# A change to a kernel

A Trainium2 kernel in Tile for eight cores. Each change is traced through the code before it is run; then its result is given, and at the end why.

## The inputs

From the reference program:

~~~python
kernel_name = 'mk_sandwich_d1_jaxref_r8_d1d55c'
~~~

The reference program's inputs, by name, type and shape, before any split over the cores:

~~~text
L0_attn_x: bfloat16 [4, 1024, 128]
L0_attn_W_dq: bfloat16 [128, 32]
L0_attn_W_uq: bfloat16 [32, 128]
L0_attn_W_dkv: bfloat16 [128, 32]
L0_attn_W_uk: bfloat16 [32, 128]
L0_attn_W_uv: bfloat16 [32, 128]
L0_attn_W_o: bfloat16 [128, 128]
L0_ffn_wqkv: bfloat16 [2, 128, 1536]
L0_ffn_q_scale: bfloat16 [2, 64]
L0_ffn_k_scale: bfloat16 [2, 64]
L0_ffn_wo: bfloat16 [2, 512, 128]
L0_ffn_ln_g: bfloat16 [2, 128]
L0_ffn_ln_b: bfloat16 [2, 128]
L0_ffn_w1: bfloat16 [2, 128, 682]
L0_ffn_b1: bfloat16 [2, 682]
L0_ffn_w2: bfloat16 [2, 341, 128]
L0_ffn_b2: bfloat16 [2, 128]
~~~

## The kernel

This version passes the check below.

~~~python
import ml_dtypes
import numpy as np
import concourse.bass as bass
from concourse import mybir
BF = mybir.dt.bfloat16
F32 = mybir.dt.float32
ACT = mybir.ActivationFunctionType
ALU = mybir.AluOpType
S = 1024
T = 580
BASE1 = 448
NEG = -1e30
CHUNKS = [(0, 256), (256, 324)]
def input_shard_spec():
    return {
        "L0_attn_x": (("core_a", "core_b"), None, None),
        "L0_attn_W_uq": (None, "hbm"),
        "L0_attn_W_uk": (None, "hbm"),
        "L0_attn_W_uv": (None, "hbm"),
    }
def _tables():
    D = 64
    half_idx = np.arange(0, D, 2, dtype=np.float64)
    inv = 1.0 / 10000.0 ** (half_idx / D)
    base = (half_idx + 0.4 * D) / (1.4 * D)
    out = np.zeros((2, 4, 128, T), np.float64)
    for h in range(2):
        t = np.arange(T) + h * BASE1
        f = inv[:, None] * t[None, :]
        power = (t - 512) / 32.0
        sc = base[:, None] ** power[None, :]
        c, s = np.cos(f), np.sin(f)
        cq = np.concatenate([c * sc, c * sc], 0)
        sq = np.concatenate([-s * sc, s * sc], 0)
        ck = np.concatenate([c / sc, c / sc], 0)
        sk = np.concatenate([-s / sc, s / sc], 0)
        for i, a in enumerate((cq, sq, ck, sk)):
            out[h, i] = np.concatenate([a, a], 0)
    return out.astype(ml_dtypes.bfloat16)
def _consts():
    ident = np.eye(128)
    r = np.arange(64)[:, None]
    q = np.arange(64)[None, :]
    cur = np.where(q >= r, 0.0, NEG)
    prev = np.where(r >= q, 0.0, NEG)
    none = np.full((64, 64), NEG)
    ev, od, ev0 = np.concatenate([cur, prev]), np.concatenate([prev, cur]), np.concatenate([cur, none])
    rep = lambda m: np.tile(m[:, None, :], (1, 4, 1)).reshape(128, 256)
    mask = np.concatenate([rep(ev), rep(od)], 1)
    mask0 = np.concatenate([rep(ev0), rep(od)], 1)
    k = np.arange(128)[:, None]
    tri = np.where(k <= np.arange(128)[None, :], 1.0, 0.0)
    selg = np.zeros((128, 256))
    selg[:64, 14] = 1
    selg[64:, 15] = 1
    etop = np.zeros((128, 128))
    etop[:64, :64] = np.eye(64)
    ebot = ident - etop
    onesp = np.zeros((128, 4, 32))
    for a in range(4):
        onesp[:, a, 8 * a:8 * a + 8] = 1
    c = np.concatenate([ident, tri, onesp.reshape(128, 128), np.zeros((128, 128)), etop, ebot, np.ones((128, 128)), mask, mask0, selg], 1)
    selb = np.zeros((128, 8, 128))
    for t in range(8):
        selb[2 * t, t, :64] = 1
        selb[2 * t + 1, t, 64:] = 1
    return c.astype(ml_dtypes.bfloat16), selb.reshape(128, 1024).astype(ml_dtypes.bfloat16)
def kernel(tc, ins, outs):
    nc = tc.nc
    out = outs[0]
    g = {k.replace("L0_attn_", "a_").replace("L0_ffn_", "f_"): v for k, v in ins.items()}
    PE, DVE, AC, PL, SP = nc.tensor, nc.vector, nc.scalar, nc.gpsimd, nc.sync
    mm = PE.matmul
    pid = nc.partition_id()
    half = pid % 2
    tab_np = _tables()
    cst_np, selb_np = _consts()
    tab_d = nc.inline_tensor(tab_np, name="ropetab")
    cst_d = nc.inline_tensor(cst_np, name="cst")
    selb_d = nc.inline_tensor(selb_np, name="selbt")
    x = g["a_x"]
    BLK = [(b * 128, min(128, T - b * 128)) for b in range(5)]
    import contextlib
    st = contextlib.ExitStack()
    with st:
        cp = st.enter_context(tc.sbuf_pool(name="const", bufs=1))
        wk = st.enter_context(tc.sbuf_pool(name="work", bufs=3))
        sm = st.enter_context(tc.sbuf_pool(name="small", bufs=4))
        def ct(shape, name, dt=BF):
            return cp.tile(shape, dt, name=name)
        st1 = contextlib.ExitStack()
        p1 = st1.enter_context(tc.sbuf_pool(name="attn", bufs=1))
        def ct1(shape, name, dt=BF):
            return p1.tile(shape, dt, name=name)
        xall = ct1([128, 8, 128], "xall")
        SP.dma_start(out=xall[:, 0:4, :], in_=x[0, 0:512, :].rearrange("(b p) c -> p b c", p=128))
        wd = ct1([128, 64], "wd")
        AC.dma_start(out=wd[:, 0:32], in_=g["a_W_dq"][:, :])
        AC.dma_start(out=wd[:, 32:64], in_=g["a_W_dkv"][:, :])
        cst = ct([128, cst_np.shape[1]], "cst")
        SP.dma_start(out=cst[:, 0:512], in_=cst_d[:, 0:512])
        wu = ct1([64, 64], "wu")
        AC.dma_start(out=wu[0:32, :], in_=g["a_W_uq"][:, :])
        AC.dma_start(out=wu[32:64, :], in_=g["a_W_uk"][:, :])
        wuv = ct1([64, 64], "wuv")
        AC.dma_start(out=wuv[32:64, :], in_=g["a_W_uv"][:, :])
        SP.dma_start(out=xall[:, 4:8, :], in_=x[0, 512:1024, :].rearrange("(b p) c -> p b c", p=128))
        cs_ = lambda i: cst[:, 128 * i:128 * i + 128]
        ident, tri, zer, etop, ebot, ones = cs_(0), cs_(1), cs_(3), cs_(4), cs_(5), cs_(6)
        onesp = cs_(2).rearrange("p (t c) -> p t c", c=32)
        tri2 = tri.unsqueeze(1).to_broadcast([128, 2, 128])
        maskA, mask0, selg = cst[:, 896:1408], cst[:, 1408:1920], cst[:, 1920:2176]
        eps = ct([128, 1], "eps", F32)
        DVE.memset(eps[:], 1e-5)
        zf = ct([128, 512], "zf")
        DVE.memset(zf[:], 0)
        wup = ct1([64, 2, 128], "wup")
        DVE.memset(wup[:], 0)
        VP = ct1([128, 8, 8, 32], "VP")
        PL.memset(VP[:, 0:4], 0)
        PL.memset(VP[:, 4:8], 0)
        for p0 in (0, 32):
            w_ = wu[p0:p0 + 32, :].rearrange("p (a j d) -> p a j d", a=2, d=8)
            A_ = wup[p0:p0 + 32, 0, :].rearrange("p (j s) -> p j s", s=32)
            B_ = wup[p0:p0 + 32, 1, :].rearrange("p (j s) -> p j s", s=32)
            DVE.tensor_copy(out=A_[:, :, 0:8], in_=w_[:, 0, :, :])
            DVE.tensor_copy(out=B_[:, 2:4, 0:8], in_=w_[:, 1, 0:2, :])
            DVE.tensor_copy(out=B_[:, 0:2, 0:8], in_=w_[:, 1, 2:4, :])
        def rstd_of(mv, n, m=128):
            r = sm.tile([128, 8], F32, name="rstd")
            AC.activation(out=r[0:m, 0:n], in_=mv[0:m, 0:n, 1], func=ACT.Ln, bias=eps[0:m, :])
            AC.activation(out=r[0:m, 0:n], in_=r[0:m, 0:n], func=ACT.Exp, scale=-0.5)
            return r
        def stats(src, mv, i, m):
            bs = sm.tile([128, 6], F32, name="bnst")
            DVE.bn_stats(out=bs[0:m, :], in_=src)
            DVE.bn_aggr(out=mv[0:m, i, :], in_=bs[0:m, :])
        def lnorm_block(src, m, dst, mv, r, i):
            DVE.tensor_scalar(out=dst, in0=src, scalar1=mv[0:m, i, 0:1], scalar2=r[0:m, i:i + 1], op0=ALU.subtract, op1=ALU.mult)
        AC.preload_act_table_set("natural_log_exp_and_others")
        SL = 1028
        QT = ct1([128, 2, S], "QT")
        KT = ct1([128, 2, S], "KT")
        every = ct([64, 8, SL], "every")
        OT = ct([64, SL], "OT")
        xnT = ct1([128, S], "xnT")
        cT = ct1([64, S], "cT")
        DVE.memset(OT[:, S:SL], 0)
        def load_rest():
            L = {}
            L["xown"] = xown = ct([128, 5, 128], "xown")
            SP.dma_start(out=xown[:, 0:4, :], in_=x[0, bass.ds(half * BASE1, 512), :].rearrange("(b p) c -> p b c", p=128))
            SP.dma_start(out=xown[0:64, 4, :], in_=x[0, bass.ds(half * BASE1 + 512, 64), :])
            SP.dma_start(out=xown[64:68, 4, :], in_=x[0, 576:580, :])
            L["woa"] = woa = ct([64, 2, 128], "woa")
            SP.dma_start(out=woa[:], in_=g["a_W_o"][:, :].rearrange("(r p) c -> p r c", p=64))
            SP.dma_start(out=cst[:, 512:2176], in_=cst_d[:, 512:2176])
            L["selb"] = ct([128, 1024], "selb")
            SP.dma_start(out=L["selb"][:], in_=selb_d[:, :])
            qk4 = ct([4, 64], "qk4")
            SP.dma_start(out=qk4[0:2, :], in_=g["f_q_scale"][:, :])
            SP.dma_start(out=qk4[2:4, :], in_=g["f_k_scale"][:, :])
            vec6 = ct([6, 128], "vec6")
            SP.dma_start(out=vec6[0:2, :], in_=g["f_ln_g"][:, :])
            SP.dma_start(out=vec6[2:4, :], in_=g["f_ln_b"][:, :])
            SP.dma_start(out=vec6[4:6, :], in_=g["f_b2"][:, :])
            b1r = ct([2, 682], "b1r")
            SP.dma_start(out=b1r[:], in_=g["f_b1"][:, :])
            tabs = ct([128, 4, T], "tabs")
            SP.dma_start(out=tabs[:], in_=tab_d[bass.ds(half, 1), :, :, :].rearrange("o k p t -> p (o k) t"))
            for nm, shp in (("wq", [128, 1536]), ("wsw", [128, 16, 2, 32]), ("wo", [128, 4, 128]), ("w1", [128, 682]), ("w2", [114, 3, 128])):
                L[nm] = [ct(shp, f"{nm}{l}") for l in range(2)]
            for l in range(2):
                SP.dma_start(out=L["wq"][l][:], in_=g["f_wqkv"][l, :, :])
                wv_ = L["wq"][l][:, 0:1024].rearrange("p (h two d) -> p h two d", two=2, d=32)
                PL.tensor_copy(out=L["wsw"][l][:, :, 0, :], in_=wv_[:, :, 1, :])
                PL.tensor_copy(out=L["wsw"][l][:, :, 1, :], in_=wv_[:, :, 0, :])
                SP.dma_start(out=L["wo"][l][:], in_=g["f_wo"][l, :, :].rearrange("(c p) n -> p c n", p=128))
                SP.dma_start(out=L["w1"][l][:], in_=g["f_w1"][l, :, :])
                SP.dma_start(out=L["w2"][l][0:114, 0:2, :], in_=g["f_w2"][l, 0:228, :].rearrange("(c p) n -> p c n", p=114))
                SP.dma_start(out=L["w2"][l][0:113, 2, :], in_=g["f_w2"][l, 228:341, :])
                SP.dma_start(out=L["w2"][l][113:114, 2, :], in_=g["f_b2"][l:l + 1, :])
            svd = ct([4, 2, 2, 64], "svd")
            for r in range(2):
                DVE.tensor_copy(out=svd[:, 0, r, :], in_=qk4[:])
                DVE.tensor_copy(out=svd[:, 1, r, 0:32], in_=qk4[:, 32:64])
                DVE.tensor_copy(out=svd[:, 1, r, 32:64], in_=qk4[:, 0:32])
            vp = pgt([128, 64])
            mm(vp[:, 0:4], lhsT=svd[:, 0, :, :].rearrange("p r d -> p (r d)"), rhs=ident[0:4, 0:4], start=True, stop=True)
            mm(vp[:, 4:8], lhsT=svd[:, 1, :, :].rearrange("p r d -> p (r d)"), rhs=ident[0:4, 0:4], start=True, stop=True)
            mm(vp[:, 8:14], lhsT=vec6[:], rhs=ident[0:6, 0:6], start=True, stop=True)
            i = 14
            for h2 in range(2):
                for (o_, n_) in HC:
                    mm(vp[0:n_, i:i + 2], lhsT=b1r[:, 341 * h2 + o_:341 * h2 + o_ + n_], rhs=ident[0:2, 0:2], start=True, stop=True)
                    i += 2
            vt_ = ct([128, 32], "vecT", F32)
            DVE.tensor_copy(out=vt_[:, 0:14], in_=vp[:, 0:14])
            DVE.tensor_copy(out=vt_[0:113, 14:26], in_=vp[0:113, 14:26])
            DVE.tensor_copy(out=vt_[96:114, 14:18], in_=vp[96:114, 14:18])
            DVE.tensor_copy(out=vt_[96:114, 20:24], in_=vp[96:114, 20:24])
            L["col"] = lambda i: vt_[:, i:i + 1]
            L["tabl"] = [ct([128, 4, T], "tabl0"), tabs]
            for l in range(2):
                for i, c_ in enumerate((l, 4 + l, 2 + l, 6 + l)):
                    DVE.tensor_scalar(out=L["tabl"][l][:, i, :], in0=tabs[:, i, :], scalar1=vt_[:, c_:c_ + 1], scalar2=None, op0=ALU.mult)
            return L
        HC = [(0, 114), (114, 114), (228, 113)]
        cc_ctx = []
        with tc.psum_pool(name="ps1", bufs=1) as ps1:
            def spt(shape=[128, 2, 512], dt=F32):
                return ps1.tile(shape, dt, name="sp", bufs=3)
            def pgt(shape=[128, 512], dt=F32):
                return ps1.tile(shape, dt, name="pg", bufs=1)
            def stats4(hb):
                mv = sm.tile([128, 4, 2], F32, name="mv1")
                for b in range(4):
                    stats(xall[:, 4 * hb + b, :], mv, b, 128)
                return mv, rstd_of(mv, 4)
            def norm4(hb, mv, r):
                xn = p1.tile([128, 4, 128], BF, name="xn", bufs=2)
                for b in range(4):
                    lnorm_block(xall[:, 4 * hb + b, :], 128, xn[:, b, :], mv, r, b)
                return xn
            def vcopy(hb, vp_):
                for a in range(2):
                    for j in range(4):
                        DVE.tensor_copy(out=VP[:, 4 * hb:4 * hb + 4, 4 * a + j, 8 * j:8 * j + 8], in_=vp_[:, :, 32 * a + 8 * j:32 * a + 8 * j + 8])
            def vmm(hb, vp_):
                for b in range(4):
                    mm(vp_[:, b, :], lhsT=cT[32:64, 512 * hb + 128 * b:512 * hb + 128 * b + 128], rhs=wuv[32:64, :], start=True, stop=True)
            def side1():
                cs = slice(512, 1024)
                mv, r = stats4(1)
                yield
                xn = norm4(1, mv, r)
                yield
                tp = pgt([128, 512], BF)
                for b in range(4):
                    PE.transpose(tp[:, 128 * b:128 * b + 128], xn[:, b, :], ident)
                DVE.tensor_copy(out=xnT[:, cs], in_=tp[:])
                yield
                cps = pgt([64, 512])
                mm(cps[:], lhsT=wd[:], rhs=xnT[:, cs], start=True, stop=True)
                DVE.tensor_copy(out=cT[:, cs], in_=cps[:])
                yield
                for ab in range(2):
                    for p0, dst in ((0, QT), (32, KT)):
                        pp = pgt()
                        mm(pp[:], lhsT=wup[p0:p0 + 32, ab, :], rhs=cT[p0:p0 + 32, cs], start=True, stop=True)
                        DVE.tensor_copy(out=dst[:, ab, cs], in_=pp[:])
                        yield
                vp_ = pgt([128, 4, 64])
                vmm(1, vp_)
                vcopy(1, vp_)
                yield
            def attn1(qc, od, side):
                units = []
                nkb = 4 * (qc + 1)
                for kb in range(nkb):
                    q0 = max(0, 128 * kb - 512 * qc)
                    n = 512 - q0
                    if n > 256:
                        for j in range(4):
                            units.append((kb, [(0, 0, 0, j), (1, 0, 1, j)], n, q0))
                    else:
                        for r in (0, 2):
                            units.append((kb, [(0, 0, 0, r), (1, 0, 0, r + 1), (0, 1, 1, (r + 2) % 4), (1, 1, 1, (r + 3) % 4)], n, q0))
                sps, pts = {}, {}
                def do_s(i):
                    kb, hs, n, q0 = units[i]
                    sp = spt()
                    if True:
                        for bk, jj, ab, j in hs:
                            rt = (j + 2 * ab) % 4
                            rr = slice(32 * rt, 32 * rt + 32)
                            mm(sp[:, bk, jj * n:jj * n + n], lhsT=KT[rr, ab, 128 * kb:128 * kb + 128], rhs=QT[rr, ab, 512 * qc + q0:512 * qc + 512], start=True, stop=True, tile_position=(32 * rt, 0))
                    nj = len(hs) // 2
                    nn = n * nj
                    pt = p1.tile([128, 2, 512], BF, name="pt", bufs=4)
                    AC.activation(out=pt[:, :, 0:nn], in_=sp[:, :, 0:nn], func=ACT.Exp, scale=float(1.0 / np.sqrt(8.0)))
                    if kb >= 4 * qc:
                        for jj in range(nj):
                            v = pt[:, :, jj * n:jj * n + 128]
                            DVE.tensor_tensor(out=v, in0=v, in1=tri2, op=ALU.mult)
                    pts[i] = pt
                def do_pv(i):
                    kb, hs, n, q0 = units[i]
                    pt = pts.pop(i)
                    seen = set()
                    for bk, jj, ab, j in hs:
                        fl = dict(start=(i == 0), stop=(i == len(units) - 1 and (len(hs) == 2 or bk == 1)))
                        rhs = pt[:, bk, jj * n:jj * n + n]
                        mm(od[32 * ab:32 * ab + 32, q0:512], lhsT=VP[:, kb, 4 * ab + j, :], rhs=rhs, tile_position=(0, 32 * ab), **fl)
                        mm(od[64 + 32 * ab:96 + 32 * ab, q0:512], lhsT=onesp[:, j, :], rhs=rhs, tile_position=(0, 64 + 32 * ab), **fl)
                    if i < len(units) - 1:
                        mm(od[0:32, 384:512], lhsT=zf[:, 0:32], rhs=zf[:, 0:128], start=False, stop=False, skip_group_check=True, tile_position=(0, 0))
                N = len(units)
                for i in range(min(3, N)):
                    do_s(i)
                for i in range(N):
                    do_pv(i)
                    if i + 3 < N:
                        do_s(i + 3)
                    if side is not None:
                        next(side, None)
            def norm_out(qc, od):
                ld = p1.tile([64, 512], F32, name="ld", bufs=2)
                AC.activation(out=ld[:], in_=od[64:128, :], func=ACT.Ln)
                AC.activation(out=ld[:], in_=ld[:], func=ACT.Exp, scale=-1.0)
                DVE.tensor_tensor(out=OT[:, 512 * qc:512 * qc + 512], in0=od[0:64, :], in1=ld[:], op=ALU.mult)
            with tc.manual_schedule(engines={mybir.EngineType.PE}):
                wf = ps1.tile([128, 512], F32, name="od", bufs=1)
                def fill(k, n=512):
                    for _ in range(k):
                        mm(wf[:, 0:n], lhsT=zf[:, 0:128], rhs=zf[:, 0:n], start=True, stop=True)
                mv, r = stats4(0)
                xn = norm4(0, mv, r)
                tp = spt([128, 512], BF)
                cs = slice(0, 512)
                fill(13)
                for b in range(4):
                    PE.transpose(tp[:, 128 * b:128 * b + 128], xn[:, b, :], ident)
                    fill(1, 256)
                DVE.tensor_copy(out=xnT[:, cs], in_=tp[:])
                fill(2)
                cps = spt([64, 512])
                mm(cps[:], lhsT=wd[:], rhs=xnT[:, cs], start=True, stop=True)
                DVE.tensor_copy(out=cT[:, cs], in_=cps[:])
                fill(3)
                for ab in range(2):
                    for p0, dst in ((0, QT), (32, KT)):
                        pp = spt([128, 512])
                        mm(pp[:], lhsT=wup[p0:p0 + 32, ab, :], rhs=cT[p0:p0 + 32, cs], start=True, stop=True)
                        e = DVE.tensor_copy if p0 == 0 else AC.copy
                        e(out=dst[:, ab, cs], in_=pp[:])
                    fill(2)
                vp_ = pgt([128, 4, 64])
                vmm(0, vp_)
                vcopy(0, vp_)
                fill(2)
                od0 = ps1.tile([128, 512], F32, name="od", bufs=1)
                attn1(0, od0, side1())
                norm_out(0, od0)
                L = load_rest()
                od1 = pgt()
                attn1(1, od1, None)
                norm_out(1, od1)
        with tc.collective(replica_groups=[list(range(8))], shared_outs=[every[:]], sems=2) as cc:
            i0 = cc.remote_dma_broadcast_einops(every[:, :, 0:512], OT[:, 0:512], remote_sem=cc.sems[0], repeat="R p f -> S p R f")
            i1 = cc.remote_dma_broadcast_einops(every[:, :, 512:SL], OT[:, 512:SL], remote_sem=cc.sems[1], repeat="R p f -> S p R f")
            cc.wait_inc(cc.sems[0], i0, acquire=[every[:, :, 0:512]])
            cc.wait_inc(cc.sems[1], i1, acquire=[every[:, :, 512:SL]])
        st1.close()
        p2 = st.enter_context(tc.sbuf_pool(name="layers", bufs=1))
        def ct2(shape, name, dt=BF):
            return p2.tile(shape, dt, name=name)
        xown, woa, selb, b2r, col = L["xown"], L["woa"], L["selb"], None, L["col"]
        wq, wsw, wo, w1, w2, tabl = (L[k] for k in ("wq", "wsw", "wo", "w1", "w2", "tabl"))
        lng = lambda l: col(8 + l)
        lnb = lambda l: col(10 + l)
        b2c = lambda l: col(12 + l)
        b1 = lambda l, i, n: col(14 + 2 * i + l)[0:n, :]
        ps = st.enter_context(tc.psum_pool(name="ps2", bufs=1))
        def pst(shape, dt=F32, name="mm", bufs=5):
            return ps.tile(shape, dt, name=name, bufs=bufs)
        XS = [ct2([128, 64 + T + 2], f"XS{l}") for l in range(2)]
        kT = [ct2([128, 4, 64 + T], f"kT{l}") for l in range(2)]
        qT = [ct2([128, 4, T], f"qT{l}") for l in range(2)]
        VO = [ct2([128, 5, 512], f"VO{l}") for l in range(2)]
        VE = [ct2([128, 6, 512], f"VE{l}") for l in range(2)]
        OTn = [ct2([128, 4, 1 + T], f"OTn{l}") for l in range(2)]
        hT2 = [ct2([128, T], f"hT2{l}") for l in range(2)]
        uT = [ct2([114, 3, T], f"uT{l}") for l in range(2)]
        z1 = ct2([128, 5, 128], "z1", F32)
        for l in range(2):
            PL.memset(XS[l][:, 0:65], 0)
            PL.memset(XS[l][:, 64 + T:66 + T], 0)
            PL.memset(kT[l][:, :, 0:64], 0)
            PL.memset(OTn[l][:, :, 0:1], 0)
            PL.memset(VE[l][64:128, 0, :], 0)
            PL.memset(uT[l][96:114, 2, :], 1.0)
        pp_ = PE.partition_id()
        ebase = (pp_ // 2) * (2 * SL) + (pp_ % 2) * BASE1
        evf = every[:].rearrange("p r f -> p (r f)")
        x1 = ct2([128, 5, 128], "x1", F32)
        def cblks(c):
            u0, n = CHUNKS[c]
            return [(b, ub, m) for b, (ub, m) in enumerate(BLK) if u0 <= ub < u0 + n]
        xa = pst([128, 512], name="ss", bufs=1)
        xb = pst([128, 2, 512], name="sp", bufs=1)
        ys = [xa[:, 0:128], xa[:, 128:256], xb[:, 0, 0:128], xb[:, 0, 128:256], xb[:, 1, 0:128]]
        mvas = [sm.tile([128, 3, 2], F32, name="mvc") for _ in range(2)]
        mvbs = [sm.tile([128, 3, 2], F32, name="mvd") for _ in range(2)]
        for mv in mvas + mvbs:
            DVE.memset(mv[:], 1.0)
        for b, (ub, m) in enumerate(BLK):
            for r in range(2):
                mm(ys[b][0:m, :], lhsT=evf[:, bass.ds(ebase + r * SL + ub, m)], rhs=woa[:, r, :], start=(r == 0), stop=(r == 1))
        def stage_x(c):
            u0, n = CHUNKS[c]
            blks = cblks(c)
            k = len(blks)
            mva, mvb = mvas[c], mvbs[c]
            for i, (b, ub, m) in enumerate(blks):
                stats(ys[b][0:m, :], mva, i, m)
            ra = rstd_of(mva, k)
            yield
            for i, (b, ub, m) in enumerate(blks):
                DVE.scalar_tensor_tensor(out=z1[0:m, b, :], in0=ys[b][0:m, :], scalar=ra[0:m, i:i + 1], in1=xown[0:m, b, :], op0=ALU.mult, op1=ALU.add)
                stats(z1[0:m, b, :], mvb, i, m)
            rb = rstd_of(mvb, k)
            yield
            tp = pst([128, 512], BF)
            for i, (b, ub, m) in enumerate(blks):
                hn = wk.tile([128, 128], BF, name="hn")
                lnorm_block(z1[0:m, b, :], m, hn[0:m, :], mvb, rb, i)
                PE.transpose(tp[:, 128 * i:128 * i + m], hn[0:m, :], ident[0:m, 0:m])
            e = DVE.tensor_copy if c == 0 else AC.copy
            e(out=XS[0][0:64, 64 + u0:64 + u0 + n], in_=tp[0:64, 0:n])
            e(out=XS[0][64:128, 65 + u0:65 + u0 + n], in_=tp[64:128, 0:n])
            mr = sm.tile([128, 3], F32, name="mr", bufs=2)
            PL.tensor_tensor(out=mr[:, 0:k], in0=mva[:, 0:k, 0], in1=ra[:, 0:k], op=ALU.mult)
            for i, (b, ub, m) in enumerate(blks):
                PL.tensor_scalar(out=x1[0:m, b, :], in0=z1[0:m, b, :], scalar1=mr[0:m, i:i + 1], scalar2=None, op0=ALU.subtract)
            yield
        s0, s1 = stage_x(0), stage_x(1)
        for _ in range(3):
            next(s0)
            next(s1)
        for i in range(60):
            if i % 20 == 0:
                wf = pst([128, 512])
            mm(wf[:, 0:128], lhsT=zf[:, 0:128], rhs=zf[:, 0:128], start=True, stop=True)
        res = ct2([128, 5, 128], "res")
        PL.memset(res[:, 4, :], 0)
        def stage_a(l, c):
            u0, n = CHUNKS[c]
            X = XS[l]
            hx = X[:, 64 + u0:64 + u0 + n]
            ss = pst([128, 512], name="ss", bufs=1)
            sums = []
            for t in range(8):
                A = pst([128, 512])
                mm(A[:, 0:n], lhsT=wq[l][:, 128 * t:128 * t + 128], rhs=hx, start=True, stop=True)
                B = pst([128, 512])
                mm(B[:, 0:n], lhsT=wsw[l][:, 2 * t:2 * t + 2, :, :].rearrange("p a b c -> p (a b c)"), rhs=hx, start=True, stop=True)
                sq = wk.tile([128, 324], BF, name="sq")
                ab_ = wk.tile([128, 324], BF, name="ab")
                AC.copy(out=ab_[:, 0:n], in_=A[:, 0:n])
                AC.activation(out=sq[:, 0:n], in_=A[:, 0:n], func=ACT.Square)
                mm(ss[:, 0:n], lhsT=selg[:, 14 - 2 * t:142 - 2 * t], rhs=sq[:, 0:n], start=(t == 0), stop=(t == 7))
                i = 0 if t < 4 else 2
                a_ = wk.tile([128, 324], BF, name="ra")
                b_ = wk.tile([128, 324], BF, name="rb")
                DVE.tensor_tensor(out=a_[:, 0:n], in0=ab_[:, 0:n], in1=tabl[l][:, i, u0:u0 + n], op=ALU.mult)
                DVE.tensor_tensor(out=b_[:, 0:n], in0=B[:, 0:n], in1=tabl[l][:, i + 1, u0:u0 + n], op=ALU.mult)
                s_ = wk.tile([128, 324], BF, name="rs", bufs=12)
                PL.tensor_tensor(out=s_[:, 0:n], in0=a_[:, 0:n], in1=b_[:, 0:n], op=ALU.add)
                sums.append(s_)
            rc = wk.tile([128, 324], F32, name="rc")
            DVE.tensor_scalar_max(rc[:, 0:n], ss[:, 0:n], 1e-24)
            rl = wk.tile([128, 324], F32, name="rl")
            AC.activation(out=rl[:, 0:n], in_=rc[:, 0:n], func=ACT.Ln)
            rn = wk.tile([128, 324], BF, name="rn")
            AC.activation(out=rn[:, 0:n], in_=rl[:, 0:n], func=ACT.Exp, scale=-0.5)
            for t in (4, 0, 5, 1, 6, 2, 7, 3):
                R = pst([128, 512])
                mm(R[:, 0:n], lhsT=selb[:, 128 * t:128 * t + 128], rhs=rn[:, 0:n], start=True, stop=True)
                dst = qT[l][:, t, u0:u0 + n] if t < 4 else kT[l][:, t - 4, 64 + u0:64 + u0 + n]
                DVE.tensor_tensor(out=dst, in0=R[:, 0:n], in1=sums[t][:, 0:n], op=ALU.mult)
        def stage_v(l, c):
            X = XS[l]
            for b, ub, m in cblks(c):
                vps = pst([128, 512])
                mm(vps[0:m, :], lhsT=X[:, 64 + ub:64 + ub + m], rhs=wq[l][:, 1024:1536], start=True, stop=True)
                AC.copy(out=VO[l][0:m, b, :], in_=vps[0:m, :])
                PL.tensor_copy(out=VE[l][0:64, b, :], in_=VO[l][0:64, b, :])
                if m == 128:
                    PL.tensor_copy(out=VE[l][64:128, b + 1, :], in_=VO[l][64:128, b, :])
        def stage_b(l, c):
            groups = []
            for b, ub, m in cblks(c):
                ws = [(2 * b, 64, 128)]
                nq = min(64, T - 64 * (2 * b + 1))
                ws.append((2 * b + 1, nq, 64 + nq))
                groups.append((b, ws))
            pend = None
            def fin(b, ws, pt):
                ncol = sum(4 * nq for _, nq, _ in ws)
                ot = pst([128, 512])
                dn = pst([128, 512])
                for par in range(2):
                    c0 = 0
                    for wi, (w, nq, nk) in enumerate(ws):
                        mm(dn[64 * par:64 * par + 64, c0:c0 + 4 * nq], lhsT=ones[0:nk, 0:64], rhs=pt[0:nk, par, c0:c0 + 4 * nq], start=True, stop=True)
                        c0 += 4 * nq
                for par in range(2):
                    c0 = 0
                    for wi, (w, nq, nk) in enumerate(ws):
                        V_ = VE[l] if wi == 0 else VO[l]
                        for hp in range(4):
                            h = 2 * hp + par
                            mm(ot[64 * par:64 * par + 64, c0:c0 + nq], lhsT=V_[0:nk, b, 64 * h:64 * h + 64], rhs=pt[0:nk, par, c0:c0 + nq], start=True, stop=True)
                            c0 += nq
                ld = wk.tile([128, 512], F32, name="lld")
                AC.activation(out=ld[:, 0:ncol], in_=dn[:, 0:ncol], func=ACT.Ln)
                AC.activation(out=ld[:, 0:ncol], in_=ld[:, 0:ncol], func=ACT.Exp, scale=-1.0)
                c0 = 0
                for wi, (w, nq, nk) in enumerate(ws):
                    DVE.tensor_tensor(out=OTn[l][:, :, 1 + 64 * w:1 + 64 * w + nq], in0=ot[:, c0:c0 + 4 * nq].rearrange("p (h q) -> p h q", q=nq), in1=ld[:, c0:c0 + 4 * nq].rearrange("p (h q) -> p h q", q=nq), op=ALU.mult)
                    c0 += 4 * nq
            for b, ws in groups:
                ncol = sum(4 * nq for _, nq, _ in ws)
                sp = pst([128, 2, 512], name="sp", bufs=1)
                mk = mask0 if b == 0 else maskA
                for par in range(2):
                    c0 = 0
                    for wi, (w, nq, nk) in enumerate(ws):
                        mrhs = mk[:, 256 * wi:256 * wi + 256].rearrange("p (h q) -> p h q", q=64)[:, :, 0:nq]
                        mm(sp[:, par, c0:c0 + 4 * nq].rearrange("p (h q) -> p h q", q=nq), lhsT=ident, rhs=mrhs, start=(wi == 0), stop=False, skip_group_check=True)
                        c0 += 4 * nq
                for wi, (w, nq, nk) in enumerate(ws):
                    for hp in range(4):
                        c0 = 256 * wi + hp * nq
                        for par in range(2):
                            pr = slice(64 * par, 64 * par + 64)
                            last = wi == len(ws) - 1 and hp == 3
                            qx = qT[l][pr, hp, 64 * w:64 * w + nq]
                            if wi == 1:
                                mm(sp[0:nk, par, c0:c0 + nq], lhsT=kT[l][pr, hp, 64 * w:64 * w + nk], rhs=qx, start=False, stop=last, skip_group_check=True)
                            else:
                                for hf in range(2):
                                    kk = 64 * (w + 1 - hf)
                                    mm(sp[64 * hf:64 * hf + 64, par, c0:c0 + nq], lhsT=kT[l][pr, hp, kk:kk + 64], rhs=qx, start=False, stop=last, skip_group_check=True, tile_position=(64 * par, 64 * hf))
                pt = wk.tile([128, 2, 512], BF, name="lpt")
                AC.activation(out=pt[:, :, 0:ncol], in_=sp[:, :, 0:ncol], func=ACT.Exp, scale=8.0)
                if pend:
                    fin(*pend)
                pend = (b, ws, pt)
            fin(*pend)
        def ln_chunk(srcs, mvname="mvc"):
            mv = sm.tile([128, 3, 2], F32, name=mvname)
            DVE.memset(mv[:], 1.0)
            for i, (s_, m) in enumerate(srcs):
                stats(s_, mv, i, m)
            return mv, rstd_of(mv, len(srcs))
        def stage_c(l, c):
            X = XS[l]
            u0, n = CHUNKS[c]
            blks = cblks(c)
            Hs = [pst([128, 128]) for _ in blks]
            for i, (b, ub, m) in enumerate(blks):
                for hf in range(2):
                    cs = slice(64 * hf, 64 * hf + 64)
                    for hp in range(4):
                        mm(Hs[i][0:m, cs], lhsT=OTn[l][:, hp, 1 + ub - hf:1 + ub - hf + m], rhs=wo[l][:, hp, cs], start=(hp == 0), stop=False)
                    mm(Hs[i][0:m, cs], lhsT=X[:, 64 + ub:64 + ub + m], rhs=ident[:, cs], start=False, stop=True)
            mv, r = ln_chunk([(Hs[i][0:m, :], m) for i, (b, ub, m) in enumerate(blks)])
            tp = pst([128, 512], BF)
            for i, (b, ub, m) in enumerate(blks):
                hn = wk.tile([128, 128], BF, name="hn")
                lnorm_block(Hs[i][0:m, :], m, hn[0:m, :], mv, r, i)
                PE.transpose(tp[:, 128 * i:128 * i + m], hn[0:m, :], ident[0:m, 0:m])
            DVE.tensor_scalar(out=hT2[l][:, u0:u0 + n], in0=tp[:, 0:n], scalar1=lng(l), scalar2=lnb(l), op0=ALU.mult, op1=ALU.add)
        def stage_d(l, c):
            u0, n = CHUNKS[c]
            for c_, (o_, n_) in enumerate(HC):
                G = pst([128, 512])
                mm(G[0:n_, 0:n], lhsT=w1[l][:, 341 + o_:341 + o_ + n_], rhs=hT2[l][:, u0:u0 + n], start=True, stop=True)
                gl = wk.tile([114, 324], BF, name="gl")
                AC.activation(out=gl[0:n_, 0:n], in_=G[0:n_, 0:n], func=ACT.Gelu, bias=b1(l, 3 + c_, n_))
                Ap = pst([128, 512])
                mm(Ap[0:n_, 0:n], lhsT=w1[l][:, o_:o_ + n_], rhs=hT2[l][:, u0:u0 + n], start=True, stop=True)
                DVE.scalar_tensor_tensor(out=uT[l][0:n_, c_, u0:u0 + n], in0=Ap[0:n_, 0:n], scalar=b1(l, c_, n_), in1=gl[0:n_, 0:n], op0=ALU.add, op1=ALU.mult)
            AC.preload_act_table_set("natural_log_exp_and_others")
        def stage_e(l, c):
            X = XS[l]
            u0, n = CHUNKS[c]
            if l == 0:
                xo = pst([128, 512])
                for hp in range(4):
                    mm(xo[:, 0:n], lhsT=wo[l][:, hp, :], rhs=OTn[l][:, hp, 1 + u0:1 + u0 + n], start=(hp == 0), stop=False)
                mm(xo[:, 0:n], lhsT=etop, rhs=X[:, 64 + u0:64 + u0 + n], start=False, stop=False)
                mm(xo[:, 0:n], lhsT=ebot, rhs=X[:, 65 + u0:65 + u0 + n], start=False, stop=False)
                for c_, (o_, n_) in enumerate(HC):
                    mm(xo[:, 0:n], lhsT=w2[l][0:114, c_, :], rhs=uT[l][0:114, c_, u0:u0 + n], start=False, stop=(c_ == 2))
                DVE.tensor_copy(out=XS[1][0:64, 64 + u0:64 + u0 + n], in_=xo[0:64, 0:n])
                DVE.tensor_copy(out=XS[1][64:128, 65 + u0:65 + u0 + n], in_=xo[64:128, 0:n])
            else:
                blks = cblks(c)
                Ys = [pst([128, 128]) for _ in blks]
                for i, (b, ub, m) in enumerate(blks):
                    for hp in range(4):
                        mm(Ys[i][0:m, :], lhsT=OTn[l][:, hp, 1 + ub:1 + ub + m], rhs=wo[l][:, hp, :], start=(hp == 0), stop=False)
                    mm(Ys[i][0:m, :], lhsT=X[:, 64 + ub:64 + ub + m], rhs=etop, start=False, stop=False)
                    mm(Ys[i][0:m, :], lhsT=X[:, 65 + ub:65 + ub + m], rhs=ebot, start=False, stop=False)
                    for c_, (o_, n_) in enumerate(HC):
                        mm(Ys[i][0:m, :], lhsT=uT[l][0:114, c_, ub:ub + m], rhs=w2[l][0:114, c_, :], start=False, stop=(c_ == 2))
                mv, r = ln_chunk([(Ys[i][0:m, :], m) for i, (b, ub, m) in enumerate(blks)])
                for i, (b, ub, m) in enumerate(blks):
                    t = wk.tile([128, 128], F32, name="t1")
                    lnorm_block(Ys[i][0:m, :], m, t[0:m, :], mv, r, i)
                    DVE.tensor_tensor(out=res[0:m, b, :], in0=t[0:m, :], in1=x1[0:m, b, :], op=ALU.add)
        allr = [ct2([128, 8, 256], "allr0"), ct2([128, 8, 384], "allr1")]
        engs = [SP, AC]
        def gather(c):
            A_ = allr[c]
            nb = 2 + c
            with tc.collective(replica_groups=[list(range(8))], shared_outs=[A_[:]], sems=1) as cc:
                (recv,) = cc.sems
                inc = cc.remote_dma_broadcast_einops(A_[:], res[:, 2 * c:2 * c + nb, :].rearrange("p b c -> p (b c)"), remote_sem=recv, repeat="R p f -> S p R f")
                cc.wait_inc(recv, inc, acquire=[A_[:]])
            V = A_[:].rearrange("p (t h) (b c) -> p h t b c", h=2, c=128)
            def st_(e, h, b0, k, p0, m, t0):
                for i in range(k):
                    o = out[:, t0 + i * m:t0 + i * m + m, :].rearrange("t p c -> p t c")
                    e.dma_start(out=o, in_=V[p0:p0 + m, h, :, b0 + i, :])
            if c == 0:
                st_(SP, 0, 0, 2, 0, 128, 0)
                st_(SP, 1, 1, 1, 4, 124, 580)
            else:
                st_(SP, 0, 0, 2, 0, 128, 256)
                st_(AC, 1, 0, 2, 0, 128, 704)
                st_(SP, 0, 2, 1, 0, 68, 512)
                st_(AC, 1, 2, 1, 0, 64, 960)
        with tc.manual_schedule(engines={mybir.EngineType.Activation}):
            stage_a(0, 0)
            stage_v(0, 0)
            stage_b(0, 0)
            stage_a(0, 1)
            stage_c(0, 0)
            stage_d(0, 0)
            stage_e(0, 0)
            stage_v(0, 1)
            stage_b(0, 1)
            stage_a(1, 0)
            stage_v(1, 0)
            stage_c(0, 1)
            stage_d(0, 1)
            stage_e(0, 1)
            stage_b(1, 0)
            stage_a(1, 1)
            stage_c(1, 0)
            stage_d(1, 0)
            stage_e(1, 0)
            gather(0)
            stage_v(1, 1)
            stage_b(1, 1)
            stage_c(1, 1)
            stage_d(1, 1)
            stage_e(1, 1)
        gather(1)
~~~

## The check

Each version is built for the chip and then run in the instruction-level simulator with its race detector on. The run must end, and the outputs must be finite and agree with the reference within bounds. A version can fail by a data race, a semaphore race, a deadlock, NaN or inf, wrong values, a read of memory that it has not written, or a refusal by the build. The simulator fills memory that was never written with NaN and refuses most reads of bytes that still belong to an earlier tile. Tile gives a tile its slot at its first write; tiles of one tag take their slots in the order in which the code first writes them, while other ready work may be reordered; a deadlock over slots is found when the kernel is built. The race detector takes semaphore waits and drains, with what follows from them, as order. Queue order serves between TensorE's matmuls and transposes, except in the row-tile case below; on another engine it does not order a compute instruction's write after an earlier compute instruction's read, whatever the distance. It also counts as data races, when nothing orders them, two engines on one PSUM bank and 32-partition quadrant, reads included; two matmuls from different row tiles of one tiling mode into one bank and quadrant; and two Pool instructions in which different Q7 cores both read or both write the same 16 partitions, the cores being counted from each operand's start partition. A wait on an engine's compute instruction covers its earlier compute instructions. Most reads of SBUF or PSUM bytes last written under another tensor's name are refused, padding included.

## Change 1, to the kernel above

~~~diff
--- before.py
+++ after.py
@@ -294,10 +294,13 @@
                         mm(od[32 * ab:32 * ab + 32, q0:512], lhsT=VP[:, kb, 4 * ab + j, :], rhs=rhs, tile_position=(0, 32 * ab), **fl)
                         mm(od[64 + 32 * ab:96 + 32 * ab, q0:512], lhsT=onesp[:, j, :], rhs=rhs, tile_position=(0, 64 + 32 * ab), **fl)
                     if i < len(units) - 1:
-                        mm(od[0:32, 384:512], lhsT=zf[:, 0:32], rhs=zf[:, 0:128], start=False, stop=False, skip_group_check=True, tile_position=(0, 0))
+                        nf = 256 if qc == 0 else 128
+                        mm(od[0:32, 512 - nf:512], lhsT=zf[:, 0:32], rhs=zf[:, 0:nf], start=False, stop=False, skip_group_check=True, tile_position=(0, 0))
                 N = len(units)
                 for i in range(min(3, N)):
                     do_s(i)
+                for i in range(5 if qc == 0 else 3):
+                    mm(od[:, :], lhsT=zf[:, 0:128], rhs=zf[:], start=True, stop=True, skip_group_check=True)
                 for i in range(N):
                     do_pv(i)
                     if i + 3 < N:
@@ -362,7 +365,7 @@
         b2c = lambda l: col(12 + l)
         b1 = lambda l, i, n: col(14 + 2 * i + l)[0:n, :]
         ps = st.enter_context(tc.psum_pool(name="ps2", bufs=1))
-        def pst(shape, dt=F32, name="mm", bufs=5):
+        def pst(shape, dt=F32, name="mb", bufs=2):
             return ps.tile(shape, dt, name=name, bufs=bufs)
         XS = [ct2([128, 64 + T + 2], f"XS{l}") for l in range(2)]
         kT = [ct2([128, 4, 64 + T], f"kT{l}") for l in range(2)]
@@ -397,6 +400,8 @@
         for b, (ub, m) in enumerate(BLK):
             for r in range(2):
                 mm(ys[b][0:m, :], lhsT=evf[:, bass.ds(ebase + r * SL + ub, m)], rhs=woa[:, r, :], start=(r == 0), stop=(r == 1))
+        for i in range(22):
+            mm(xb[:, 1, 256:384], lhsT=zf[:, 0:128], rhs=zf[:, 0:128], start=True, stop=True)
         def stage_x(c):
             u0, n = CHUNKS[c]
             blks = cblks(c)
@@ -428,10 +433,6 @@
         for _ in range(3):
             next(s0)
             next(s1)
-        for i in range(60):
-            if i % 20 == 0:
-                wf = pst([128, 512])
-            mm(wf[:, 0:128], lhsT=zf[:, 0:128], rhs=zf[:, 0:128], start=True, stop=True)
         res = ct2([128, 5, 128], "res")
         PL.memset(res[:, 4, :], 0)
         def stage_a(l, c):
@@ -441,14 +442,17 @@
             ss = pst([128, 512], name="ss", bufs=1)
             sums = []
             for t in range(8):
-                A = pst([128, 512])
+                A = pst([128, 512], name="ma", bufs=3)
                 mm(A[:, 0:n], lhsT=wq[l][:, 128 * t:128 * t + 128], rhs=hx, start=True, stop=True)
-                B = pst([128, 512])
+                B = pst([128, 512], name="ma", bufs=3)
                 mm(B[:, 0:n], lhsT=wsw[l][:, 2 * t:2 * t + 2, :, :].rearrange("p a b c -> p (a b c)"), rhs=hx, start=True, stop=True)
                 sq = wk.tile([128, 324], BF, name="sq")
                 ab_ = wk.tile([128, 324], BF, name="ab")
                 AC.copy(out=ab_[:, 0:n], in_=A[:, 0:n])
-                AC.activation(out=sq[:, 0:n], in_=A[:, 0:n], func=ACT.Square)
+                if t % 2:
+                    AC.activation(out=sq[:, 0:n], in_=A[:, 0:n], func=ACT.Square)
+                else:
+                    PL.tensor_tensor(out=sq[:, 0:n], in0=ab_[:, 0:n], in1=ab_[:, 0:n], op=ALU.mult)
                 mm(ss[:, 0:n], lhsT=selg[:, 14 - 2 * t:142 - 2 * t], rhs=sq[:, 0:n], start=(t == 0), stop=(t == 7))
                 i = 0 if t < 4 else 2
                 a_ = wk.tile([128, 324], BF, name="ra")
@@ -458,14 +462,16 @@
                 s_ = wk.tile([128, 324], BF, name="rs", bufs=12)
                 PL.tensor_tensor(out=s_[:, 0:n], in0=a_[:, 0:n], in1=b_[:, 0:n], op=ALU.add)
                 sums.append(s_)
+                yield
             rc = wk.tile([128, 324], F32, name="rc")
             DVE.tensor_scalar_max(rc[:, 0:n], ss[:, 0:n], 1e-24)
             rl = wk.tile([128, 324], F32, name="rl")
             AC.activation(out=rl[:, 0:n], in_=rc[:, 0:n], func=ACT.Ln)
             rn = wk.tile([128, 324], BF, name="rn")
             AC.activation(out=rn[:, 0:n], in_=rl[:, 0:n], func=ACT.Exp, scale=-0.5)
+            yield
             for t in (4, 0, 5, 1, 6, 2, 7, 3):
-                R = pst([128, 512])
+                R = pst([128, 512], name="ma", bufs=3)
                 mm(R[:, 0:n], lhsT=selb[:, 128 * t:128 * t + 128], rhs=rn[:, 0:n], start=True, stop=True)
                 dst = qT[l][:, t, u0:u0 + n] if t < 4 else kT[l][:, t - 4, 64 + u0:64 + u0 + n]
                 DVE.tensor_tensor(out=dst, in0=R[:, 0:n], in1=sums[t][:, 0:n], op=ALU.mult)
@@ -478,6 +484,7 @@
                 PL.tensor_copy(out=VE[l][0:64, b, :], in_=VO[l][0:64, b, :])
                 if m == 128:
                     PL.tensor_copy(out=VE[l][64:128, b + 1, :], in_=VO[l][64:128, b, :])
+                yield
         def stage_b(l, c):
             groups = []
             for b, ub, m in cblks(c):
@@ -535,8 +542,10 @@
                                     mm(sp[64 * hf:64 * hf + 64, par, c0:c0 + nq], lhsT=kT[l][pr, hp, kk:kk + 64], rhs=qx, start=False, stop=last, skip_group_check=True, tile_position=(64 * par, 64 * hf))
                 pt = wk.tile([128, 2, 512], BF, name="lpt")
                 AC.activation(out=pt[:, :, 0:ncol], in_=sp[:, :, 0:ncol], func=ACT.Exp, scale=8.0)
+                yield
                 if pend:
                     fin(*pend)
+                    yield
                 pend = (b, ws, pt)
             fin(*pend)
         def ln_chunk(srcs, mvname="mvc"):
@@ -549,7 +558,8 @@
             X = XS[l]
             u0, n = CHUNKS[c]
             blks = cblks(c)
-            Hs = [pst([128, 128]) for _ in blks]
+            H4 = pst([128, 4, 128])
+            Hs = [H4[:, i, :] for i in range(len(blks))]
             for i, (b, ub, m) in enumerate(blks):
                 for hf in range(2):
                     cs = slice(64 * hf, 64 * hf + 64)
@@ -589,7 +599,8 @@
                 DVE.tensor_copy(out=XS[1][64:128, 65 + u0:65 + u0 + n], in_=xo[64:128, 0:n])
             else:
                 blks = cblks(c)
-                Ys = [pst([128, 128]) for _ in blks]
+                Y4 = pst([128, 4, 128])
+                Ys = [Y4[:, i, :] for i in range(len(blks))]
                 for i, (b, ub, m) in enumerate(blks):
                     for hp in range(4):
                         mm(Ys[i][0:m, :], lhsT=OTn[l][:, hp, 1 + ub:1 + ub + m], rhs=wo[l][:, hp, :], start=(hp == 0), stop=False)
@@ -624,30 +635,29 @@
                 st_(AC, 1, 0, 2, 0, 128, 704)
                 st_(SP, 0, 2, 1, 0, 68, 512)
                 st_(AC, 1, 2, 1, 0, 64, 960)
+        def cde(l, c):
+            stage_c(l, c)
+            yield
+            stage_d(l, c)
+            yield
+            stage_e(l, c)
+            yield
+        def merge(*gs):
+            gs = list(gs)
+            while gs:
+                for g_ in list(gs):
+                    if next(g_, "end") == "end":
+                        gs.remove(g_)
+        def chain(*gs):
+            for g_ in gs:
+                yield from g_
         with tc.manual_schedule(engines={mybir.EngineType.Activation}):
-            stage_a(0, 0)
-            stage_v(0, 0)
-            stage_b(0, 0)
-            stage_a(0, 1)
-            stage_c(0, 0)
-            stage_d(0, 0)
-            stage_e(0, 0)
-            stage_v(0, 1)
-            stage_b(0, 1)
-            stage_a(1, 0)
-            stage_v(1, 0)
-            stage_c(0, 1)
-            stage_d(0, 1)
-            stage_e(0, 1)
-            stage_b(1, 0)
-            stage_a(1, 1)
-            stage_c(1, 0)
-            stage_d(1, 0)
-            stage_e(1, 0)
+            merge(stage_a(0, 0), stage_v(0, 0))
+            merge(stage_b(0, 0), chain(stage_a(0, 1), stage_v(0, 1)))
+            merge(chain(cde(0, 0)), stage_b(0, 1))
+            merge(stage_a(1, 0), chain(stage_v(1, 0), cde(0, 1)))
+            merge(stage_b(1, 0), chain(stage_a(1, 1), stage_v(1, 1)))
+            merge(cde(1, 0), stage_b(1, 1))
             gather(0)
-            stage_v(1, 1)
-            stage_b(1, 1)
-            stage_c(1, 1)
-            stage_d(1, 1)
-            stage_e(1, 1)
+            merge(cde(1, 1))
         gather(1)
~~~

### Trace

1. Hunks in order.
   - attn1: the zero-add on `od[0:32, ...]` widens to 256 columns for qc=0, and 5 or 3 zero matmuls go over all of `od` before `do_pv(0)`.
   - `pst`: the default tag becomes "mb" with 2 buffers.
   - After the `ys` matmuls, 22 fills go into `xb[:, 1, 256:384]`; the 60 fills through `wf` are removed.
   - stage_a: A, B and R move to tag "ma" with 3 buffers, even-t `sq` moves to Pool, and yields are added.
   - stage_v and stage_b: yields.
   - stage_c and stage_e: one tile `H4` or `Y4` [128,4,128] replaces two or three tiles.
   - Schedule: `cde`, `merge` and `chain` interleave the stages, and stage_v(0,1) and stage_v(1,1) move earlier.

2. PSUM space in ps2. "mb" takes 2 banks, "ma" 3, "ss" 1, and "sp" ([128,2,512] F32, 4 KiB) 2. That makes 8 of 8. `H4` is 4·128·4 = 2048 bytes, exactly one bank. ps1 keeps 3·2+1+1 = 8.

3. Do the fills on `od` damage the sums? For qc=0 unit 0 is kb=0, n=512, q0=0. The fills write zeros with start=True; then `do_pv(0)` has `start=(i == 0)` and writes columns 0:512 of quadrants 0 and 1 (values, ab 0 and 1) and 2 and 3 (ones), one start per quadrant. Each overwrites, so the fill leaves no trace. The widened add at i=0 covers columns 256:512 of quadrant 0, whose bits `do_pv(0)` set over 0:512, so it adds zero. A middle unit, kb=2 (n=256, four heads), still has start=False, and the last unit skips the add. All these matmuls contract over 128 rows, so no second row tile enters the bank. PE is under `tc.manual_schedule` here, which fixes the order.

4. Slots for those fills. `od0` follows `wf` in tag "od", which only PE writes. `od1` is a "pg" tile, first written by its fills after three `do_s`. The earlier "pg" holders are side1's and load_rest's `vp`. attn1(0) has 4+4+2+2 = 12 units and side1 has 9 yields, so side1 is done; `vp` is drained by DVE copies that need no later PE work. "sp" has 3 buffers for the three `do_s`. No cycle.

5. Do the 22 fills in `xb` bank 1 spoil `ys[4]` = `xb[:, 1, 0:128]`? As the Trainium skill's PSUM page states, a start clears bits over the bank, not data. `ys[4]` ends with `stop=(r == 1)` before the fills in code order, so its data stay. The hazard would be a fill between r=0 and r=1, because r=1 would then overwrite. PE is not under manual schedule here, and `zf` is ready long before `evf`. However, same-bank TensorE accesses within one tensor are kept in queue order; and even fills hoisted while the collective is awaited would land before r=0, which starts afresh. r=0 and r=1 have the same inputs and become ready together. DVE's read of `ys[4]` shares the bank and is put after the fills by the same-bank dependency between two engines. Columns 256:384 are never read.

6. Pool `sq`. `PL.tensor_tensor(out=sq, in0=ab_, in1=ab_)` touches SBUF only, bf16, all operands from partition 0. `ab_` is written by `AC.copy` just before. Core k meets its own partitions in every operand. DVE's read of `ab_` is unaffected. Squaring a bf16-rounded value costs about 2^-8 relative per term, and `sq` was already bf16.

7. Several groups in `H4`. Block 0 half 0 runs hp 0..3 and then the ident matmul with stop=True; half 1 starts next, then block 1. Each group closes before the next start clears the bank's bits. Could PE reorder blocks whose OTn arrive separately? They are in one tensor and bank, so queue order holds; the two halves in the old 128-column tile relied on the same order. All stats come after all matmuls in the trace, so DVE reads follow PE writes. `Y4` is alike, with up to 3 of 4 slices used; rows 68:128 of the last slice are not read.

8. Slot order with "mb"=2. `fin` holds dn and ot, with no yield inside. stage_c holds `H4` and tp; stage_d holds G and Ap in turn; stage_e holds one; stage_v holds one vps until its copy, before its yield. None is held across a yield. `ss` is held across stage_a's yields with 1 buffer, but no merge contains two live stage_a's. "sp" is consumed by the Exp before stage_b's first yield. "lpt" has 3 buffers and holds at most pt and pend; "rs" has 12 for 8 sums. At each new first write in code order the needed older tile is already finished, and Activation follows the same order, so no slot cycle forms.

9. Is everything written before it is read under the merges?
   - stage_b(0,0): windows 0..3 reach kT column 64·3+128 = 320, written by stage_a(0,0) as 64:320. VE blocks 0 and 1 and VO come from stage_v(0,0), finished in the first merge, but for VE[64:128, 0], which is memset.
   - stage_a(0,1) beside it writes kT from 320: disjoint.
   - stage_b(0,1): w=9 reads kT to 576+68 = 644, the end. VE[64:128, 2] came from block 1 and VE[0:64, 2] from stage_v(0,1), in the preceding merge.
   - cde(0,0): OTn columns 0..256, with column 0 memset. stage_e(0,0) writes XS[1] upper rows 65:321.
   - stage_a(1,0) reads XS[1] 64:320: ready. stage_e(0,1), merged beside it, writes 320 up (lower) and 321 up (upper).
   - stage_c(0,1) starts at OTn column 256, from stage_b(0,0), and the rest came from stage_b(0,1).
   - stage_a(1,1), stage_v(1,1) follow stage_e(0,1). stage_e(1,0) reads upper column 320: written.
   - gather(0) needs res blocks 0 and 1, from cde(1,0). gather(1) follows cde(1,1), and `res[:, 4, :]` is memset.

10. Generator mechanics. `next(g_, "end")` returns None on a yield, so a generator is removed only when finished. Every stage call of the old list appears once. stage_c, d and e have no yield and are called as plain functions in `cde`. stage_d is not split, so its Gelu calls stay together before the table preload.

11. Removed `wf` fills: nothing read them. The collectives keep their own semaphores.

12. Weighing. Nothing found is certain or likely to fail. The riskiest new access is the start=True fill in `xb`'s bank beside `ys[4]`, closed by `stop=(r == 1)` ahead of it and by same-bank order. The forecast is that the version passes.

Verdict before the run: it passes the check (chance of passing: 86 in 100).

### Result

The version passed the check.

## Why change 1 passed

A near version deadlocked:

~~~text
concourse.bass_interp.DeadlockException: Deadlock detected!
Tile mvc_2655 (needed by I-2656, InstMemset from kernel.py::553) is waiting for a slot of tag 'mvc' (without tag= or offset=, a tile's tag is its name) of pool 'small' (bufs=4); all of that tag's slots are held by mvc_1819, mvc_2286, mvc_2409, mvc_2578.
Tile sp_2030 (needed by I-2031, InstMatmult from kernel.py::528) is waiting for a slot of tag 'sp' (without tag= or offset=, a tile's tag is its name) of pool 'ps2' (bufs=1); all of that tag's slots are held by sp_1983.
[cut]
~~~

From that version to this one:

~~~diff
--- before.py
+++ after.py
@@ -559,5 +559,6 @@
             u0, n = CHUNKS[c]
             blks = cblks(c)
-            Hs = [pst([128, 128]) for _ in blks]
+            H4 = pst([128, 4, 128])
+            Hs = [H4[:, i, :] for i in range(len(blks))]
             for i, (b, ub, m) in enumerate(blks):
                 for hf in range(2):
@@ -599,5 +600,6 @@
             else:
                 blks = cblks(c)
-                Ys = [pst([128, 128]) for _ in blks]
+                Y4 = pst([128, 4, 128])
+                Ys = [Y4[:, i, :] for i in range(len(blks))]
                 for i, (b, ub, m) in enumerate(blks):
                     for hp in range(4):
~~~

The tightest place is tag "mb", cut to two slots by `name="mb", bufs=2`. `cblks(1)` gives three blocks (ub 256, 384, 512). Every `Hs[i]` stays live until `lnorm_block(Hs[i]...)`, which needs `r`; `rstd_of` runs only after statistics of all blocks. `H4 = pst([128, 4, 128])` makes them one tile of 4·128·4 = 2048 bytes, one bank. With `tp` that is two slots. `Y4` does the same in `stage_e` for l=1.

The near version took one "mb" tile per block. At c=1 the third block's first matmul waits for a slot, the first two are held until `r`, and `r` needs the third block: a cycle. At c=0 the two tiles fit, because `Hs[0]` is last read before the first transpose writes `tp`. The starting kernel had `bufs=5`, enough for three tiles and `tp`.

The printed part of the message names 'mvc' and 'sp', not 'mb'. These are likely knock-on waits: the `DVE.memset(mv[:], 1.0)` of later `ln_chunk` calls runs ahead until four slots are taken, and "sp" waits on an Exp behind the stuck `rstd_of` in Activation's manual order. The rule, from the message, is that a tile waits while all its tag's slots are held. Tile finds this at build, so nothing reaches a chip.

The trace in hindsight. The forecast was right, and step 8 decided it: "stage_c holds `H4` and tp" is exactly two "mb" slots. It did not say that separate tiles would need three at c=1, which is what the near run shows.

Step 12 is false for the chip where it says "closed by `stop=(r == 1)`". The Trainium skill's PSUM page says the last-matmul flag has no observable effect on hardware; what protects the sum there is that both matmuls come first and a later start clears bits, not data.

Step 4's "earlier "pg" holders are side1's and load_rest's `vp`" omits the `vp_` of `vmm(0, vp_)`; it too is drained, by `vcopy(0, vp_)`.

The pass settles, for the simulator, the slot order under the merges and the accumulation order within `H4` and `Y4`.

To carry over. When a PSUM tag's buffer count is cut, count for each chunk how many tiles of the tag are live before the first can be released, including those held for a statistic over all blocks. Waits printed on other tags may only be knock-on effects.
